# A change to a kernel

A Trainium2 kernel in Tile for eight cores. Each change is traced through the code before it is run; then its result is given, and at the end why.

## The inputs

From the reference program:

~~~python
kernel_name = 'mk_macaron_d1_jaxref_r4_3ccc56'
~~~

The reference program's inputs, by name, type and shape, before any split over the cores:

~~~text
L0_attn_x: bfloat16 [8, 512, 256]
L0_attn_wq_w: bfloat16 [256, 256]
L0_attn_wk_w: bfloat16 [256, 256]
L0_attn_wv_w: bfloat16 [256, 256]
L0_attn_q_norm_w: bfloat16 [256]
L0_attn_k_norm_w: bfloat16 [256]
L0_attn_alpha_w: bfloat16 [1, 16384]
L0_attn_theta_w: bfloat16 [1, 16384]
L0_attn_eta_w: bfloat16 [1, 16384]
L0_attn_mem_w0: bfloat16 [512, 256]
L0_attn_mem_w1: bfloat16 [256, 512]
L0_attn_mem_ln_w: bfloat16 [256]
L0_ffn_router_w: bfloat16 [256, 8]
L0_ffn_router_b: bfloat16 [8]
L0_ffn_sw1: bfloat16 [256, 512]
L0_ffn_sb1: bfloat16 [512]
L0_ffn_sw2: bfloat16 [512, 256]
L0_ffn_sb2: bfloat16 [256]
L0_ffn_rw1: bfloat16 [8, 256, 512]
L0_ffn_rb1: bfloat16 [8, 512]
L0_ffn_rw2: bfloat16 [8, 512, 256]
L0_ffn_rb2: bfloat16 [8, 256]
~~~

## The kernel

This version passes the check below.

~~~python
from concourse import mybir
from concourse.masks import make_identity
BF = mybir.dt.bfloat16
F32 = mybir.dt.float32
I32 = mybir.dt.int32
ALU = mybir.AluOpType
ACT = mybir.ActivationFunctionType
AX = mybir.AxisListType.X
G8 = [list(range(8))]
AXES = ("core_a", "core_b", "hbm")
NCH = 8
MAGIC = 1585592812.0 + 30000.0
RP, RQ, RC = 3.335, 5.0016, 0.375
def input_shard_spec():
    return {
        "L0_attn_x": (AXES, None, None),
        "L0_attn_mem_w0": (AXES, None),
        "L0_attn_mem_w1": (None, AXES),
    }
def kernel(tc, ins, outs):
    nc = tc.nc
    out = outs[0]
    I = lambda n: ins["L0_" + n][:]
    V, S, P, T = nc.vector, nc.scalar, nc.gpsimd, nc.tensor
    with tc.sbuf_pool(name="const", bufs=1) as cp, tc.sbuf_pool(name="wk", bufs=1) as wk, \
            tc.sbuf_pool(name="wk2", bufs=2) as wk2, tc.sbuf_pool(name="sm", bufs=2) as sm, \
            tc.psum_pool(name="ps", bufs=1) as pp:
        UPT = ["hps", "ysum"]
        def ct(shape, dt, name):
            return cp.tile(shape, dt, name=name)
        X0 = ct([128, 4, 256], BF, "X0")
        nc.sync.dma_start(out=X0[:], in_=I("attn_x")[0].rearrange("(j p) d -> p j d", p=128))
        warm = ct([128, 1], F32, "warm")
        V.memset(warm[:], 0.0)
        S.activation(warm[:], warm[:], ACT.Gelu)
        rw = ct([128, 2, 8], BF, "rw")
        nc.sync.dma_start(out=rw[:], in_=I("ffn_router_w").rearrange("(k p) e -> p k e", p=128))
        rbr = ct([1, 8], BF, "rbr")
        nc.sync.dma_start(out=rbr[:], in_=I("ffn_router_b").unsqueeze(0))
        b1raw = ct([36, 128], BF, "b1raw")
        b2 = ct([9, 256], BF, "b2")
        nc.sync.dma_start(out=b1raw[0:32], in_=I("ffn_rb1").rearrange("e (m p) -> (e m) p", p=128))
        nc.scalar.dma_start(out=b1raw[32:36], in_=I("ffn_sb1").rearrange("(m p) -> m p", p=128))
        nc.scalar.dma_start(out=b2[0:8], in_=I("ffn_rb2"))
        nc.scalar.dma_start(out=b2[8:9], in_=I("ffn_sb2").unsqueeze(0))
        w1 = [ct([128, 2, 512], BF, f"w1_{e}") for e in range(9)]
        w2 = [ct([128, 4, 256], BF, f"w2_{e}") for e in range(9)]
        wraw = {nm: ct([128, 2, 256], BF, f"w{nm}raw") for nm in ("q", "k", "v")}
        m0raw = ct([64, 256], BF, "m0raw")
        m1raw = ct([128, 2, 64], BF, "m1raw")
        aw = ct([128, 3, 256], BF, "aw")
        nraw = ct([1, 2, 256], BF, "nraw")
        lnraw = ct([2, 128], BF, "lnraw")
        def load_w(nm):
            nc.sync.dma_start(out=wraw[nm][:], in_=I(f"attn_w{nm}_w").rearrange("(k p) h -> p k h", p=128))
        for e in range(9):
            s1 = I("ffn_rw1")[e] if e < 8 else I("ffn_sw1")
            s2 = I("ffn_rw2")[e] if e < 8 else I("ffn_sw2")
            nc.sync.dma_start(out=w1[e][:], in_=s1.rearrange("(k p) h -> p k h", p=128))
            nc.sync.dma_start(out=w2[e][:], in_=s2.rearrange("(k p) h -> p k h", p=128))
            if e == 1:
                for i, nm in enumerate(("alpha", "eta", "theta")):
                    for h in range(2):
                        nc.scalar.dma_start(out=aw[64 * h:64 * h + 64, i, :], in_=I(f"attn_{nm}_w")[0].rearrange("(n d) -> n d", d=256))
                nc.scalar.dma_start(out=nraw[:, 0, :], in_=I("attn_q_norm_w").unsqueeze(0))
                nc.scalar.dma_start(out=nraw[:, 1, :], in_=I("attn_k_norm_w").unsqueeze(0))
                nc.scalar.dma_start(out=lnraw[:], in_=I("attn_mem_ln_w").rearrange("(k p) -> k p", p=128))
            if e == 4:
                load_w("k")
                load_w("v")
            if e == 6:
                nc.sync.dma_start(out=m0raw[:], in_=I("attn_mem_w0"))
                nc.sync.dma_start(out=m1raw[:], in_=I("attn_mem_w1").rearrange("(k p) h -> p k h", p=128))
        load_w("q")
        ident = ct([128, 128], BF, "ident")
        make_identity(nc, ident[:])
        onesD = ct([128, 128], BF, "onesD")
        V.memset(onesD[:], 1.0 / 256)
        onesf = ct([128, 128], F32, "onesf")
        V.memset(onesf[:], 1.0)
        ones1 = ct([1, 128], BF, "ones1")
        V.memset(ones1[:], 1.0)
        hm = ct([128, 2, 128], F32, "hm")
        V.memset(hm[:], 0.0)
        V.memset(hm[0:64, 0, :], 1.0)
        V.memset(hm[64:128, 1, :], 1.0)
        mhalf = ct([128, 1], F32, "mhalf")
        V.memset(mhalf[:], -0.5)
        phalf = ct([128, 1], F32, "phalf")
        V.memset(phalf[:], 0.5)
        def rsq(dst, src, scale, eps, n):
            tmp = sm.tile([128, n], F32, name=f"rsq{n}")
            V.tensor_scalar(out=tmp[:], in0=src, scalar1=scale, scalar2=eps, op0=ALU.mult, op1=ALU.add)
            P.tensor_tensor(out=dst, in0=tmp[:], in1=mhalf[:].broadcast_to((128, n)), op=ALU.pow)
        class Cyc:
            def __init__(self, tags):
                self.tags, self.i = tags, 0
            def __call__(self, shape, dt, name):
                self.i += 1
                return pp.tile(shape, dt, name=name, tag=self.tags[self.i % len(self.tags)])
        pro_up, pro_dn = Cyc(["bu0", "bu1", "hps", "ysum"]), Cyc(["bd", "yp0", "yp1", "misc"])
        def tp(dst, src, k, m, q=pro_dn):
            t_ = q([128, 512], BF, "tpp")
            T.transpose(t_[0:m, 0:k], src, ident[0:k, 0:k])
            V.tensor_copy(dst, t_[0:m, 0:k])
        b1 = ct([128, 36], F32, "b1")
        wT = {nm: ct([128, 2, 256], BF, f"w{nm}T") for nm in ("q", "k", "v")}
        lnM = ct([128, 2], F32, "lnM0")
        nbc = ct([128, 2, 256], F32, "nbc")
        Wb = wk2.tile([128, 512], BF, name="Wb")
        M = wk2.tile([128, 512], F32, name="M")
        def prep_w(nm):
            for a in range(2):
                t_ = pro_dn([128, 256], BF, "tpp")
                for b in range(2):
                    T.transpose(t_[:, 128 * b:128 * b + 128], wraw[nm][:, b, 128 * a:128 * a + 128], ident[:])
                V.tensor_copy(wT[nm][:, a, :], t_[:])
        def prep_misc():
            tp(lnM[:], lnraw[:], 2, 128)
            nps = pro_dn([128, 512], F32, "nps")
            T.matmul(nps[:], lhsT=ones1[:], rhs=nraw[:].rearrange("o a d -> o (a d)"), start=True, stop=True)
            V.tensor_copy(nbc[:].rearrange("p a d -> p (a d)"), nps[:])
        def prep_mem():
            for k in range(2):
                tp(Wb[:, 64 * k:64 * k + 64], m0raw[:, 128 * k:128 * k + 128], 64, 128)
                dupw = sm.tile([128, 2, 64], BF, name="dupw")
                P.tensor_copy(dupw[:], m1raw[:, k, :].unsqueeze(1).broadcast_to((128, 2, 64)))
                tp(Wb[:, 256 + 128 * k:384 + 128 * k], dupw[:].rearrange("p a b -> p (a b)"), 128, 128)
            P.tensor_copy(Wb[:, 128:256], m1raw[:].rearrange("p a b -> p (a b)"))
            P.tensor_copy(M[:], Wb[:])
        xTs = ct([128, 4, 2, 128], BF, "xTs")
        wE = [ct([128, 9], F32, f"wE{j}") for j in range(4)]
        def ln_a(X):
            st = sm.tile([128, 6], F32, name="st")
            V.bn_stats(out=st[:], in_=X)
            mv = sm.tile([128, 2], F32, name="mv")
            V.bn_aggr(out=mv[:], in_=st[:])
            rstd = sm.tile([128, 1], F32, name="rstd")
            rsq(rstd[:], mv[:, 1:2], 1.0, 1e-5, 1)
            return mv, rstd
        def ln_b(X, mv, rstd):
            nmr = sm.tile([128, 1], F32, name="nmr")
            V.scalar_tensor_tensor(out=nmr[:], in0=mv[:, 0:1], scalar=-1.0, in1=rstd[:], op0=ALU.mult, op1=ALU.mult)
            hi = sm.tile([128, 256], BF, name="hi")
            V.tensor_scalar(out=hi[:], in0=X, scalar1=rstd[:], scalar2=nmr[:], op0=ALU.mult, op1=ALU.add)
            return nmr, hi
        def pre(j, X, acc, up, dn):
            mv, rstd = ln_a(X)
            yield
            nmr, hi = ln_b(X, mv, rstd)
            xf = wk.tile([128, 256], F32, name="xf")
            P.tensor_scalar(out=xf[:], in0=X, scalar1=rstd[:], scalar2=nmr[:], op0=ALU.mult, op1=ALU.add)
            lo = wk.tile([128, 256], BF, name="lo")
            P.tensor_tensor(out=lo[:], in0=xf[:], in1=hi[:], op=ALU.subtract)
            yield
            tp_ = up([128, 4, 128], BF, "tpx")
            for k in range(2):
                T.transpose(tp_[:, k, :], hi[:, 128 * k:128 * k + 128], ident[:])
            for k in range(2):
                T.transpose(tp_[:, 2 + k, :], lo[:, 128 * k:128 * k + 128], ident[:])
            S.copy(xTs[:, j], tp_[:, 0:2])
            xl = wk.tile([128, 2, 128], BF, name="xl")
            V.tensor_copy(xl[:], tp_[:, 2:4])
            yield
            lgp = dn([128, 8], F32, "lgp")
            for k in range(2):
                T.matmul(lgp[:], lhsT=xTs[:, j, k, :], rhs=rw[:, k, :], start=(k == 0), stop=False)
            for k in range(2):
                T.matmul(lgp[:], lhsT=xl[:, k, :], rhs=rw[:, k, :], start=False, stop=False)
            T.matmul(lgp[:], lhsT=ones1[:], rhs=rbr[:], start=False, stop=True)
            yield
            lg = sm.tile([128, 8], F32, name="lg")
            V.tensor_copy(lg[:], lgp[:])
            mx = sm.tile([128, 8], F32, name="mx")
            V.max(out=mx[:], in_=lg[:])
            d = sm.tile([128, 8], F32, name="d")
            V.tensor_scalar(out=d[:], in0=lg[:], scalar1=mx[:, 0:1], scalar2=None, op0=ALU.subtract)
            yield
            th = sm.tile([128, 8], F32, name="th")
            S.activation(th[:], d[:], ACT.Tanh, scale=0.5)
            yield
            den = sm.tile([128, 8], F32, name="den")
            V.tensor_scalar(out=den[:], in0=th[:], scalar1=-1.0, scalar2=1.0, op0=ALU.mult, op1=ALU.add)
            V.reciprocal(den[:], den[:])
            ex = sm.tile([128, 8], F32, name="ex")
            V.scalar_tensor_tensor(out=ex[:], in0=th[:], scalar=1.0, in1=den[:], op0=ALU.add, op1=ALU.mult)
            sme = sm.tile([128, 1], F32, name="sme")
            V.reduce_sum(out=sme[:], in_=ex[:], axis=AX)
            V.tensor_scalar(out=sme[:], in0=sme[:], scalar1=2.0, scalar2=None, op0=ALU.mult)
            V.reciprocal(sme[:], sme[:])
            V.scalar_tensor_tensor(out=ex[:], in0=lg[:], scalar=mx[:, 1:2], in1=ex[:], op0=ALU.is_ge, op1=ALU.mult)
            w = wE[j]
            V.memset(w[:, 8:9], 0.5)
            V.tensor_scalar(out=w[:, 0:8], in0=ex[:], scalar1=sme[:], scalar2=None, op0=ALU.mult)
            wb = sm.tile([128, 9], BF, name="wb")
            V.tensor_copy(wb[:], w[:])
            yield
            wTp = dn([128, 128], BF, "wTp")
            T.transpose(wTp[0:9, :], wb[:], ident[:])
            wTs = sm.tile([9, 128], BF, name="wTs")
            V.tensor_copy(wTs[:], wTp[0:9, :])
            yield
            bp = dn([128, 256], F32, "bp")
            T.matmul(bp[:], lhsT=wTs[:], rhs=b2[:], start=True, stop=True)
            V.tensor_tensor(out=acc, in0=bp[:], in1=X, op=ALU.add)
            yield
        def up_u(j, e, up, tag):
            u_ = up([128, 4, 128], F32, "up")
            for m in range(4):
                for k in range(2):
                    T.matmul(u_[:, m, :], lhsT=w1[e][:, k, 128 * m:128 * m + 128], rhs=xTs[:, j, k, :], start=(k == 0), stop=(k == 1))
            h1 = wk2.tile([128, 4, 128], BF, name="h1", tag=tag)
            for m in range(4):
                S.activation(h1[:, m, :], u_[:, m, :], ACT.Gelu, bias=b1[:, 4 * e + m:4 * e + m + 1])
            return h1
        def dn_u(e, h1, dn):
            d_ = dn([128, 256], F32, "dn")
            for m in range(4):
                T.matmul(d_[:], lhsT=h1[:, m, :], rhs=w2[e][:, m, :], start=(m == 0), stop=(m == 3))
            return d_
        def acc_u(j, e, d_, acc, fin):
            V.scalar_tensor_tensor(out=(fin if e == 8 else acc), in0=d_[:], scalar=wE[j][:, e:e + 1], in1=acc, op0=ALU.mult, op1=ALU.add)
        def experts(j, acc, fin, up, dn, tag="h1"):
            h1 = up_u(j, 0, up, tag)
            for e in range(9):
                yield "P"
                hn = up_u(j, e + 1, up, tag) if e < 8 else None
                d_ = dn_u(e, h1, dn)
                h1 = hn
                yield "D"
                acc_u(j, e, d_, acc, fin)
        def run(g):
            for _ in g:
                pass
        nrm_all = [ct([128, 8, 2], F32, f"nrm{t}") for t in range(NCH)]
        dln_all = [ct([128, 8, 2], F32, f"dln{t}") for t in range(NCH)]
        kk_all = [ct([128, 2048], BF, f"kka{t}") for t in range(NCH)]
        kT_all = [t_[:, 0:1024].rearrange("p (k R n) -> p k R n", k=2, R=8) for t_ in kk_all]
        ktm_all = [t_[:, 1024:2048].rearrange("p (b d) -> p b d", b=4) for t_ in kk_all]
        yr = [ct([128, 8, 128], BF, f"yr{t}") for t in range(2)]
        dyT_all = [ct([128, 2, 8, 64], BF, f"dyTa{t}") for t in range(2)]
        dytm_all = [ct([128, 4, 256], BF, f"dytma{t}") for t in range(2)]
        sc_all = [ct([128, 8, 4], F32, f"sc_all{j}") for j in range(4)]
        fW0 = ct([128, 2, 8, 64], BF, "fW0")
        fW1 = ct([128, 4, 256], BF, "fW1")
        fX = [kk_all[j][:].rearrange("p (R d) -> p R d", R=8) for j in range(4)]
        shared = [t_[:] for t_ in nrm_all + dln_all + kk_all + yr + dyT_all + dytm_all + sc_all + [fW0, fW1]]
        X1 = ct([128, 4, 256], F32, "X1")
        ktm = ct([128, 4, 256], BF, "ktm")
        kTo = ct([128, 8, 2, 64], BF, "kTo")
        VK = ct([128, 8, 2, 64], F32, "VK")
        qtm = ct([128, 4, 256], F32, "qtm")
        qT = ct([128, 4, 2, 128], BF, "qT")
        xn2Ts = ct([128, 4, 2, 128], BF, "xn2Ts")
        beta = ct([128, 8], F32, "beta")
        eta = ct([128, 8], F32, "eta")
        cth = ct([128, 8], F32, "cth")
        with tc.collective(replica_groups=G8, shared_outs=shared, sems=70) as cc:
            semi = [0]
            def bc(dst, src, acq, **kw):
                s_ = cc.sems[semi[0]]
                semi[0] += 1
                n = cc.remote_dma_broadcast_einops(dst, src, remote_sem=s_, **kw)
                cc.wait_inc(s_, n, acquire=[acq])
            def rms_a(nm, j, dn):
                ps = dn([128, 256], F32, "pj")
                for k in range(2):
                    T.matmul(ps[:], lhsT=xn2Ts[:, j, k, :], rhs=wT[nm][:, k, :], start=(k == 0), stop=(k == 1))
                th = wk.tile([128, 256], F32, name="pth")
                S.activation(th[:], ps[:], ACT.Tanh, scale=0.5)
                return ps, th
            def rms_b(ps, th):
                u = sm.tile([128, 256], F32, name="pu_")
                V.scalar_tensor_tensor(out=u[:], in0=th[:], scalar=1.0, in1=ps[:], op0=ALU.add, op1=ALU.mult)
                return u
            def rms_c(u):
                ms = sm.tile([128, 1], F32, name="ms")
                jk = wk.tile([128, 256], BF, name="junk")
                S.activation(jk[:], u[:], ACT.Square, accum_out=ms[:])
                return ms
            def rms_d(ms):
                r = sm.tile([128, 1], F32, name="pr")
                rsq(r[:], ms[:], 1.0 / 256, 4e-6, 1)
                return r
            def rms_e(widx, r, u, dst):
                V.scalar_tensor_tensor(out=dst, in0=u[:], scalar=r[:], in1=nbc[:, widx, :], op0=ALU.mult, op1=ALU.mult)
            def kv_block(j, up, dn):
                X = X1[:, j, :]
                mv, rstd = ln_a(X)
                yield "XD"
                nmr, hi = ln_b(X, mv, rstd)
                yield "P"
                tp_ = up([128, 2, 128], BF, "tpx2")
                for k in range(2):
                    T.transpose(tp_[:, k, :], hi[:, 128 * k:128 * k + 128], ident[:])
                S.copy(xn2Ts[:, j], tp_[:])
                yield "D"
                dots = sm.tile([128, 3], F32, name="dots")
                for i in range(3):
                    junk = sm.tile([128, 256], BF, name="junk2")
                    V.scalar_tensor_tensor(out=junk[:], in0=hi[:], scalar=1.0, in1=aw[:, i, :], op0=ALU.mult, op1=ALU.mult, accum_out=dots[:, i:i + 1])
                yield "P"
                ps, th = rms_a("k", j, dn)
                yield "XD"
                u = rms_b(ps, th)
                yield "P"
                ms = rms_c(u)
                kps = up([128, 512], F32, "kps")
                dps = kps[:, 256:262].rearrange("p (a b) -> p a b", b=3)
                for h in range(2):
                    T.matmul(dps[:, h, :], lhsT=hm[:, h, :], rhs=dots[:], start=True, stop=True)
                ps = kps[:, 0:256].rearrange("p (a b) -> p a b", b=128)
                for k in range(2):
                    for kk in range(2):
                        T.matmul(ps[:, k, :], lhsT=wT["v"][:, kk, 128 * k:128 * k + 128], rhs=xn2Ts[:, j, kk, :], start=(kk == 0), stop=(kk == 1))
                th = wk.tile([128, 2, 128], F32, name="vth")
                S.activation(th[:], ps, ACT.Tanh, scale=0.5)
                yield "XD"
                r = rms_d(ms)
                sc = sm.tile([128, 2, 3], F32, name="sc")
                V.tensor_copy(sc[:], dps)
                scs = sm.tile([128, 2, 2], F32, name="scs")
                V.tensor_copy(scs[:], sc[:, :, 0:2])
                bc(sc_all[j][:], scs[:].rearrange("p h i -> p (h i)"), sc_all[j][:], repeat="R p f -> S p R f")
                vv = wk.tile([128, 2, 128], F32, name="vv")
                V.scalar_tensor_tensor(out=vv[:], in0=th[:], scalar=1.0, in1=ps, op0=ALU.add, op1=ALU.mult)
                yield "XD"
                rms_e(1, r, u, ktm[:, j, :])
                for h in range(2):
                    t = 2 * j + h
                    bc(ktm_all[t], ktm[64 * h:64 * h + 64, j, :], ktm_all[t], repeat="R (a b) f -> S (R a) b f", sizes=dict(b=4))
                yield "P"
                t_ = up([128, 2, 128], BF, "tpk")
                for k in range(2):
                    T.transpose(t_[:, k, :], ktm[:, j, 128 * k:128 * k + 128], ident[:])
                S.copy(kTo[:, 2 * j:2 * j + 2].rearrange("p c k n -> p k c n"), t_[:].rearrange("p k (c n) -> p k c n", n=64))
                yield "XD"
                for h in range(2):
                    t = 2 * j + h
                    bc(kT_all[t], kTo[:, t], kT_all[t], repeat="R p k f -> S p k R f")
                for k in range(2):
                    V.scalar_tensor_tensor(out=VK[:, 2 * j:2 * j + 2, k, :], in0=vv[:, k, :].rearrange("p (c n) -> p c n", n=64), scalar=0.5, in1=kTo[:, 2 * j:2 * j + 2, k, :], op0=ALU.mult, op1=ALU.subtract)
                be = sm.tile([128, 4], F32, name="be")
                V.reduce_sum(out=be[:], in_=sc_all[j][:].rearrange("p R c -> p c R"), axis=AX)
                yield "P"
                tht = sm.tile([128, 4], F32, name="tht")
                S.activation(tht[:], be[:], ACT.Tanh, scale=0.5 / 8)
                tht2 = sm.tile([128, 2], F32, name="tht2")
                S.activation(tht2[:], sc[:, :, 2], ACT.Tanh, scale=0.5)
                yield "XD"
                tv = tht[:].rearrange("p (h i) -> p i h", i=2)
                V.tensor_scalar(out=beta[:, 2 * j:2 * j + 2], in0=tv[:, 0], scalar1=-0.5, scalar2=0.5, op0=ALU.mult, op1=ALU.add)
                V.tensor_scalar(out=eta[:, 2 * j:2 * j + 2], in0=tv[:, 1], scalar1=0.5, scalar2=0.5, op0=ALU.mult, op1=ALU.add)
                c0 = 0.5 * 0.01 * 2.0 / 131072.0
                V.tensor_scalar(out=cth[:, 2 * j:2 * j + 2], in0=tht2[:], scalar1=c0, scalar2=c0, op0=ALU.mult, op1=ALU.add)
            def q_block(j, up, dn):
                ps, th = rms_a("q", j, dn)
                yield "XD"
                u = rms_b(ps, th)
                yield "P"
                ms = rms_c(u)
                yield "XD"
                r = rms_d(ms)
                yield "XD"
                rms_e(0, r, u, qtm[:, j, :])
                qb = sm.tile([128, 256], BF, name="qb")
                V.tensor_copy(qb[:], qtm[:, j, :])
                P.tensor_tensor(out=qtm[:, j, :], in0=qtm[:, j, :], in1=X1[:, j, :], op=ALU.add)
                yield "P"
                t_ = up([128, 2, 128], BF, "tpq")
                for k in range(2):
                    T.transpose(t_[:, k, :], qb[:, 128 * k:128 * k + 128], ident[:])
                S.copy(qT[:, j], t_[:])
            class Thread:
                def __init__(self, gens):
                    self.gens, self.i, self.kind = gens, 0, None
                    self.win = -1
                    self.fresh()
                def fresh(self):
                    if self.i < len(self.gens):
                        self.g, self.kind, self.need = self.gens[self.i]
                    else:
                        self.g, self.kind, self.need = None, None, None
                def ready(self, cls=None):
                    if self.g is None or (self.need is not None and not done[self.need]):
                        return False
                    if "X" in self.kind and self.win == cur[0]:
                        return False
                    return cls is None or cls in self.kind
                def step(self):
                    self.win = cur[0]
                    try:
                        self.kind = next(self.g)
                        self.need = None
                    except StopIteration:
                        done[self.i_name()] = True
                        self.i += 1
                        self.fresh()
                def i_name(self):
                    return self.names[self.i]
            done = {}
            cur = [0]
            def window():
                cur[0] += 1
            def thread(items):
                for n, _, _, _ in items:
                    done.setdefault(n, False)
                th_ = Thread.__new__(Thread)
                th_.names = [n for n, _, _, _ in items]
                Thread.__init__(th_, [(g, k, need) for _, g, k, need in items])
                return th_
            def pump(th_, cls=None, n=1):
                for _ in range(n):
                    if not th_.ready(cls):
                        return
                    th_.step()
            def finish(name, *ths):
                while not done[name]:
                    window()
                    for th_ in ths:
                        if not done[name]:
                            pump(th_)
            bg_up, bg_dn, bg_k = Cyc(["bu0"]), Cyc(["bd"]), Cyc(["bu1"])
            def blk(j):
                return X1[:, j, :]
            man = tc.manual_schedule()
            man.__enter__()
            pres = [pre(j, X0[:, j, :], blk(j), pro_up, pro_dn) for j in range(4)]
            tp(b1[:], b1raw[:], 36, 128)
            for _ in range(3):
                next(pres[0])
            next(pres[1])
            run(pres[0])
            def chain(gs):
                for g in gs:
                    yield from g
            plist = chain(pres[1:])
            E0 = experts(0, blk(0), blk(0), pro_up, pro_dn, "h1")
            E1 = experts(1, blk(1), blk(1), pro_up, pro_dn, "h1b")
            next(E0)
            for e in range(9):
                for _ in range(2):
                    try:
                        next(E0)
                    except StopIteration:
                        pass
                for _ in range(4):
                    next(plist, None)
                if e == 2:
                    next(E1)
                if e > 2:
                    next(E1)
                    next(E1)
                if e == 3:
                    prep_misc()
                if e == 6:
                    prep_w("k")
                if e == 7:
                    prep_w("v")
                if e == 8:
                    prep_mem()
            K0 = kv_block(0, pro_up, pro_dn)
            for _ in K0:
                next(E1, None)
            run(E1)
            run(plist)
            prep_w("q")
            Et = thread([("f2", experts(2, blk(2), blk(2), bg_up, bg_dn), "P", None), ("f3", experts(3, blk(3), blk(3), bg_up, bg_dn), "P", None)])
            Kt = thread([("k1", kv_block(1, bg_k, bg_k), "D", None), ("q0", q_block(0, bg_k, bg_k), "P", None),
                         ("k2", kv_block(2, bg_k, bg_k), "D", "f2"), ("q1", q_block(1, bg_k, bg_k), "P", None),
                         ("q2", q_block(2, bg_k, bg_k), "P", None), ("k3", kv_block(3, bg_k, bg_k), "D", "f3"),
                         ("q3", q_block(3, bg_k, bg_k), "P", None)])
            epsr = ct([2, 64], BF, "epsr")
            ones2b = ct([2, 128], BF, "ones2b")
            V.memset(ones2b[:], 1.0)
            eh = 1e-6
            import struct
            bits = struct.unpack("<I", struct.pack("<f", eh))[0]
            hi_ = struct.unpack("<f", struct.pack("<I", bits & 0xFFFF0000))[0]
            V.memset(epsr[:], eh - hi_)
            V.memset(epsr[0:1], hi_)
            E = None
            Sx = lnS = None
            clip = None
            HAs = hps = None
            def b2_(a):
                return a.unsqueeze(1).broadcast_to((128, 2, 64))
            def st64(n):
                return wk.tile([128, 64], F32, name=n)
            for t in range(NCH):
                be_ = beta[:, t:t + 1]
                et_ = eta[:, t:t + 1]
                ct_ = cth[:, t:t + 1]
                last = t == NCH - 1
                kTt = kT_all[t]
                if t == 0:
                    hps = pp.tile([128, 512], F32, name="hps", tag="hps")
                    for h in range(2):
                        for k in range(2):
                            T.matmul(hps[64 * h:64 * h + 64, 0:256], lhsT=Wb[:, 64 * k:64 * k + 64], rhs=kTt[:, k, 4 * h:4 * h + 4, :].rearrange("p b n -> p (b n)"), start=(k == 0), stop=(k == 1))
                    Hc = hps[:, 0:256]
                else:
                    Hs = wk2.tile([128, 256], F32, name="Hs")
                    V.scalar_tensor_tensor(out=Hs[:], in0=hps[:, 256:512], scalar=clip[:], in1=HAs[:], op0=ALU.mult, op1=ALU.add)
                    Hc = Hs[:]
                    Wn = wk2.tile([128, 512], BF, name="Wb")
                    V.scalar_tensor_tensor(out=Wn[:, 256:512], in0=gp[:, 256:512], scalar=clip[:], in1=A[:, 256:512], op0=ALU.mult, op1=ALU.add)
                tT = wk2.tile([128, 256], F32, name="tT")
                S.activation(tT[:], Hc, ACT.Tanh, scale=0.5)
                uT = wk2.tile([128, 256], BF, name="uT")
                V.scalar_tensor_tensor(out=uT[:], in0=tT[:], scalar=1.0, in1=Hc, op0=ALU.add, op1=ALU.mult)
                W1T = Wb if t == 0 else Wn
                ysend = wk2.tile([128, 8, 2, 64], BF, name="ysend")
                yps = []
                for h in range(2):
                    yp = pp.tile([128, 2, 256], F32, name=f"yp{h}", tag=f"yp{h}")
                    yps.append(yp)
                    for k in range(2):
                        T.matmul(yp[:, k, :], lhsT=W1T[64 * h:64 * h + 64, 256 + 128 * k:384 + 128 * k], rhs=uT[64 * h:64 * h + 64, :], start=True, stop=True)
                if t > 0:
                    cG = wk2.tile([128, 512], F32, name="cG")
                    S.activation(cG[:, 0:256], gp[:, 0:256], ACT.Copy, scale=clip[:])
                for h in range(2):
                    o_ = ysend[:, 4 * h:4 * h + 4].rearrange("p b k n -> p k b n")
                    i_ = yps[h][:].rearrange("p k (b n) -> p k b n", n=64)
                    if h == 0:
                        S.mul(o_, i_, 0.5)
                    else:
                        V.tensor_scalar(out=o_, in0=i_, scalar1=0.5, scalar2=None, op0=ALU.mult)
                bc(yr[t % 2][:], ysend[:].rearrange("p b k n -> p b (k n)"), yr[t % 2][:], rearrange="R p S f -> S p R f")
                if t > 0:
                    V.tensor_tensor(out=Wn[:, 0:256], in0=A[:, 0:256], in1=cG[:, 0:256], op=ALU.add)
                    lnN = sm.tile([128, 2], F32, name="lnN")
                    V.scalar_tensor_tensor(out=lnN[:], in0=red[:], scalar=clip[:], in1=lnA[:], op0=ALU.mult, op1=ALU.add)
                    lnSn = sm.tile([128, 2], F32, name="lnSn")
                    if E is None:
                        V.tensor_scalar(out=lnSn[:], in0=red[:], scalar1=clip[:], scalar2=None, op0=ALU.mult)
                    else:
                        V.scalar_tensor_tensor(out=lnSn[:], in0=red[:], scalar=clip[:], in1=lnE[:], op0=ALU.mult, op1=ALU.add)
                    lnS, Wb, lnM = lnSn, Wn, lnN
                hps2 = pp.tile([128, 512], F32, name="hps2", tag="hps")
                Hp = hps2[:, 0:256]
                kv = kTt.rearrange("p k R (a b) -> p k b (R a)", b=4)
                for b in range(4):
                    for k in range(2):
                        T.matmul(hps2[:, 64 * b:64 * b + 64], lhsT=kv[:, k, b], rhs=Wb[:, 64 * k:64 * k + 64], start=(k == 0), stop=(k == 1))
                sps = pp.tile([128, 512], F32, name="sps", tag="misc")
                S1, S2, S3 = sps[:, 0:64], sps[:, 64:128], sps[:, 128:192]
                T.matmul(S1, lhsT=ones2b[:], rhs=epsr[:], start=True, stop=False)
                t2 = wk2.tile([128, 256], F32, name="t2")
                S.activation(t2[:], Hp, ACT.Tanh, scale=0.5)
                Hsb = wk2.tile([128, 256], F32, name="Hsb")
                S.copy(Hsb[:], Hp)
                cln = sm.tile([128, 2], F32, name="cln")
                V.tensor_scalar(out=cln[:], in0=lnM[:], scalar1=ct_, scalar2=None, op0=ALU.mult)
                L2 = sm.tile([128, 2], F32, name="L2")
                V.tensor_tensor(out=L2[:], in0=cln[:], in1=lnM[:], op=ALU.mult)
                ncln = sm.tile([128, 2], F32, name="ncln")
                V.tensor_scalar(out=ncln[:], in0=cln[:], scalar1=-1.0, scalar2=None, op0=ALU.mult)
                LA = wk.tile([128, 2, 64], F32, name="LA")
                L2b = wk.tile([128, 2, 128], BF, name="L2b")
                cVK = wk.tile([128, 2, 64], F32, name="cVK")
                for k in range(2):
                    V.tensor_scalar(out=LA[:, k, :], in0=VK[:, t, k, :], scalar1=cln[:, k:k + 1], scalar2=None, op0=ALU.mult)
                    S.activation(L2b[:, k, :], onesD[:], ACT.Copy, scale=L2[:, k:k + 1])
                if t > 0:
                    S.activation(cG[:, 256:512], gp[:, 256:512], ACT.Copy, scale=clip[:])
                    Mn = wk2.tile([128, 512], F32, name="M")
                    P.tensor_tensor(out=Mn[:], in0=A[:], in1=cG[:], op=ALU.add)
                    if E is None:
                        Sn = cG
                    else:
                        Sn = wk2.tile([128, 512], F32, name="Sn")
                        P.tensor_tensor(out=Sn[:], in0=E[:], in1=cG[:], op=ALU.add)
                    Sx, M = Sn, Mn
                sg = wk2.tile([128, 256], F32, name="sg")
                V.tensor_scalar(out=sg[:], in0=t2[:], scalar1=0.5, scalar2=0.5, op0=ALU.mult, op1=ALU.add)
                htm = wk2.tile([128, 4, 2, 64], BF, name="htm")
                sgv = sg[:].rearrange("p (b n) -> p b n", n=64)
                Hpv = Hsb[:].rearrange("p (b n) -> p b n", n=64)
                V.tensor_tensor(out=htm[:, :, 0, :], in0=sgv, in1=Hpv, op=ALU.mult)
                window()
                pump(Et, "D")
                pump(Et, "P")
                pump(Kt, None, 2)
                pump(Et, "D")
                ysum = pp.tile([128, 512], F32, name="ysum", tag="ysum")
                for r_ in range(8):
                    T.matmul(ysum[:, 0:128], lhsT=ident[:], rhs=yr[t % 2][:, r_, :], start=(r_ == 0), stop=(r_ == 7))
                yv = ysum[:, 0:128].rearrange("p (k n) -> p k n", k=2)
                y2 = wk.tile([128, 2, 64], BF, name="y2")
                S.activation(y2[:], yv, ACT.Square)
                lay = wk.tile([128, 2, 64], BF, name="lay")
                V.tensor_tensor(out=lay[:], in0=LA[:], in1=yv, op=ALU.mult)
                T.matmul(S1, lhsT=onesD[:], rhs=y2[:, 0, :], start=False, stop=False)
                T.matmul(S1, lhsT=onesD[:], rhs=y2[:, 1, :], start=False, stop=True)
                for k in range(2):
                    T.matmul(S2, lhsT=L2b[:, k, :], rhs=y2[:, k, :], start=(k == 0), stop=(k == 1))
                for k in range(2):
                    T.matmul(S3, lhsT=onesD[:], rhs=lay[:, k, :], start=(k == 0), stop=(k == 1))
                L2y = wk.tile([128, 2, 64], F32, name="L2y")
                for k in range(2):
                    S.activation(L2y[:, k, :], yv[:, k, :], ACT.Copy, scale=L2[:, k:k + 1])
                S.activation(cVK[:], VK[:, t], ACT.Copy, scale=ct_)
                window()
                pump(Et, "P")
                pump(Kt, "P")
                z0, q1, q2, q3, r = map(st64, ("z0", "q1", "q2", "q3", "r"))
                V.tensor_scalar(out=z0[:].bitcast(I32), in0=S1.bitcast(I32), scalar1=-0.5, scalar2=MAGIC, op0=ALU.mult, op1=ALU.add)
                V.tensor_tensor(out=q1[:], in0=z0[:], in1=z0[:], op=ALU.mult)
                V.scalar_tensor_tensor(out=q2[:], in0=q1[:], scalar=-1.0 / (RC * RC), in1=S1, op0=ALU.mult, op1=ALU.mult)
                V.scalar_tensor_tensor(out=q3[:], in0=q2[:], scalar=RP, in1=q2[:], op0=ALU.add, op1=ALU.mult)
                V.scalar_tensor_tensor(out=r[:], in0=q3[:], scalar=RQ, in1=z0[:], op0=ALU.add, op1=ALU.mult)
                p_, r2, q_, r3, t_ = map(st64, ("p_", "r2", "q_", "r3", "t_"))
                u1 = wk.tile([128, 2, 64], F32, name="u1")
                u2 = wk.tile([128, 2, 64], F32, name="u2")
                V.tensor_tensor(out=p_[:], in0=r[:], in1=S2, op=ALU.mult)
                V.tensor_tensor(out=r2[:], in0=r[:], in1=r[:], op=ALU.mult)
                P.tensor_tensor(out=u2[:], in0=LA[:], in1=b2_(r[:]), op=ALU.mult)
                V.tensor_tensor(out=q_[:], in0=p_[:], in1=S3, op=ALU.subtract)
                V.tensor_tensor(out=r3[:], in0=r2[:], in1=r[:], op=ALU.mult)
                V.tensor_tensor(out=u1[:], in0=L2y[:], in1=b2_(r2[:]), op=ALU.mult)
                V.tensor_tensor(out=t_[:], in0=q_[:], in1=r3[:], op=ALU.mult)
                V.tensor_tensor(out=u1[:], in0=u2[:], in1=u1[:], op=ALU.subtract)
                v_ = wk.tile([128, 2, 64], F32, name="v_")
                V.tensor_tensor(out=v_[:], in0=b2_(t_[:]), in1=yv, op=ALU.mult)
                dyT = wk.tile([128, 2, 64], BF, name="dyT")
                V.tensor_tensor(out=dyT[:], in0=v_[:], in1=u1[:], op=ALU.add)
                dva, dma = dyT_all[t % 2], dytm_all[t % 2]
                bc(dva[:], dyT[:], dva[:], repeat="R p k f -> S p k R f")
                tpd = pp.tile([128, 512], BF, name="tpd", tag="misc")
                for k in range(2):
                    T.transpose(tpd[0:64, 128 * k:128 * k + 128], dyT[:, k, :], ident[:])
                dytm = wk.tile([64, 256], BF, name="dytm")
                S.copy(dytm[:], tpd[0:64, 0:256])
                bc(dma[:], dytm[:], dma[:], repeat="R (a b) f -> S (R a) b f", sizes=dict(b=4))
                a_ = wk2.tile([128, 4, 64], F32, name="a_")
                V.scalar_tensor_tensor(out=a_[:], in0=sgv, scalar=1.0, in1=htm[:, :, 0, :], op0=ALU.subtract, op1=ALU.mult)
                ds = wk2.tile([128, 4, 64], F32, name="ds")
                P.tensor_tensor(out=ds[:], in0=sgv, in1=a_[:], op=ALU.subtract)
                P.tensor_copy(htm[:, :, 1, :], htm[:, :, 0, :])
                A = wk2.tile([128, 512], F32, name="A")
                lnA = sm.tile([128, 2], F32, name="lnA")
                if t == 0:
                    E = lnE = None
                    S.activation(A[:], M[:], ACT.Copy, scale=be_)
                    V.tensor_scalar(out=lnA[:], in0=lnM[:], scalar1=be_, scalar2=None, op0=ALU.mult)
                else:
                    E = wk.tile([128, 512], F32, name="E")
                    lnE = sm.tile([128, 2], F32, name="lnE")
                    S.activation(E[:], Sx[:], ACT.Copy, scale=et_)
                    V.tensor_scalar(out=lnE[:], in0=lnS[:], scalar1=et_, scalar2=None, op0=ALU.mult)
                    V.scalar_tensor_tensor(out=A[:], in0=M[:], scalar=be_, in1=E[:], op0=ALU.mult, op1=ALU.add)
                    V.scalar_tensor_tensor(out=lnA[:], in0=lnM[:], scalar=be_, in1=lnE[:], op0=ALU.mult, op1=ALU.add)
                window()
                pump(Et, "D")
                pump(Et, "P")
                pump(Kt, None, 2)
                if not last:
                    if t % 2 == 1:
                        finish("k%d" % (t // 2 + 1), Kt, Et)
                    kTn = kT_all[t + 1]
                    hps = pp.tile([128, 512], F32, name="hps", tag="hps")
                    def hmm(src, c):
                        for h in range(2):
                            for k in range(2):
                                T.matmul(hps[64 * h:64 * h + 64, c:c + 256], lhsT=src[:, 64 * k:64 * k + 64], rhs=kTn[:, k, 4 * h:4 * h + 4, :].rearrange("p b n -> p (b n)"), start=(k == 0), stop=(k == 1))
                    Ab = wk2.tile([128, 128], BF, name="Ab")
                    V.tensor_copy(Ab[:], A[:, 0:128])
                    hmm(Ab, 0)
                    HAs = wk2.tile([128, 256], F32, name="HAs")
                    S.copy(HAs[:], hps[:, 0:256])
                yh = wk.tile([128, 2, 64], F32, name="yh")
                V.tensor_tensor(out=yh[:], in0=b2_(r[:]), in1=yv, op=ALU.mult)
                dsend = sm.tile([128, 2], F32, name="dsend")
                e1 = wk.tile([128, 2, 64], F32, name="e1")
                for k in range(2):
                    V.scalar_tensor_tensor(out=e1[:, k, :], in0=yh[:, k, :], scalar=ncln[:, k:k + 1], in1=cVK[:, k, :], op0=ALU.mult, op1=ALU.add)
                for k in range(2):
                    e2 = wk.tile([128, 64], F32, name="e2")
                    V.scalar_tensor_tensor(out=e2[:], in0=e1[:, k, :], scalar=1.0, in1=yh[:, k, :], op0=ALU.mult, op1=ALU.mult, accum_out=dsend[:, k:k + 1])
                dhp = pp.tile([128, 2, 256], F32, name="dhp", tag="yp0")
                dh = dhp[:, 0, :].rearrange("p (b n) -> p b n", n=64)
                dv = dva[:].rearrange("p k R (a b) -> p k b (R a)", b=4)
                for b in range(4):
                    for k in range(2):
                        T.matmul(dh[:, b, :], lhsT=dv[:, k, b], rhs=Wb[:, 128 + 64 * k:192 + 64 * k], start=(k == 0), stop=(k == 1))
                dH = wk2.tile([128, 4, 64], BF, name="dH")
                V.tensor_tensor(out=dH[:], in0=dh, in1=ds[:], op=ALU.mult)
                bc(dln_all[t][:], dsend[:], dln_all[t][:], repeat="R p f -> S p R f")
                gp = pp.tile([128, 512], F32, name="gp", tag="ysum")
                nsend = sm.tile([128, 2], F32, name="nsend")
                jk = wk2.tile([128, 256], BF, name="gjunk")
                for k in range(2):
                    for b in range(4):
                        T.matmul(gp[:, 128 + 64 * k:192 + 64 * k], lhsT=dma[:, b, 128 * k:128 * k + 128], rhs=htm[:, b, 0, :], start=(b == 0), stop=(b == 3))
                S.activation(jk[:, 128:256], gp[:, 128:256], ACT.Square, accum_out=nsend[:, 0:1])
                for k in range(2):
                    for b in range(4):
                        T.matmul(gp[:, 64 * k:64 * k + 64], lhsT=ktm_all[t][:, b, 128 * k:128 * k + 128], rhs=dH[:, b, :], start=(b == 0), stop=(b == 3))
                S.activation(jk[:, 0:128], gp[:, 0:128], ACT.Square, accum_out=nsend[:, 1:2])
                bc(nrm_all[t][:], nsend[:], nrm_all[t][:], repeat="R p f -> S p R f")
                if not last:
                    Gb = wk2.tile([128, 128], BF, name="Gb")
                    V.tensor_copy(Gb[:], gp[:, 0:128])
                red = sm.tile([128, 2], F32, name="red")
                V.reduce_sum(out=red[:], in_=dln_all[t][:].rearrange("p R c -> p c R"), axis=AX)
                dq = sm.tile([128, 1], F32, name="dq")
                dqj = sm.tile([128, 2], F32, name="dqj")
                V.scalar_tensor_tensor(out=dqj[:], in0=red[:], scalar=1.0, in1=red[:], op0=ALU.mult, op1=ALU.mult, accum_out=dq[:])
                if not last:
                    hmm(Gb, 256)
                tps = pp.tile([128, 32], F32, name="tps", tag="misc")
                T.matmul(tps[:, 16:17], lhsT=onesf[:], rhs=dq[:], start=True, stop=True)
                T.matmul(tps[:, 0:16], lhsT=onesf[:], rhs=nrm_all[t][:].rearrange("p R c -> p (R c)"), start=True, stop=True)
                for b in range(4):
                    T.matmul(gp[:, 256:512], lhsT=htm[:, b].rearrange("p a n -> p (a n)"), rhs=dma[:, b, :], start=(b == 0), stop=(b == 3))
                window()
                pump(Et, "D")
                pump(Et, "P")
                pump(Kt, "P")
                tot = sm.tile([128, 1], F32, name="tot")
                V.reduce_sum(out=tot[:], in_=tps[:, 0:17], axis=AX)
                P.tensor_tensor(out=tot[:], in0=tot[:], in1=phalf[:], op=ALU.pow)
                V.tensor_scalar(out=tot[:], in0=tot[:], scalar1=1e-6, scalar2=1.0, op0=ALU.add, op1=ALU.max)
                clip = sm.tile([128, 1], F32, name="clip")
                V.reciprocal(clip[:], tot[:])
            finish("q3", Kt, Et)
            Wn = wk2.tile([128, 512], BF, name="Wb")
            V.scalar_tensor_tensor(out=Wn[:], in0=gp[:], scalar=clip[:], in1=A[:], op0=ALU.mult, op1=ALU.add)
            lnN = sm.tile([128, 2], F32, name="lnN")
            V.scalar_tensor_tensor(out=lnN[:], in0=red[:], scalar=clip[:], in1=lnA[:], op0=ALU.mult, op1=ALU.add)
            Wb, lnM = Wn, lnN
            bc(fW0[:], Wb[:, 0:128].rearrange("p (k n) -> p k n", k=2), fW0[:], repeat="R p k f -> S p k R f")
            bc(fW1[:], Wb[0:64, 256:512], fW1[:], repeat="R (a b) f -> S (R a) b f", sizes=dict(b=4))
            lnd = wk.tile([128, 2, 128], F32, name="lnd")
            lnp = pp.tile([128, 512], F32, name="lnp", tag="misc")
            for k in range(2):
                V.tensor_scalar(out=lnd[:, k, :], in0=ident[:], scalar1=lnM[:, k:k + 1], scalar2=None, op0=ALU.mult)
                T.matmul(lnp[:, 128 * k:128 * k + 128], lhsT=onesf[:], rhs=lnd[:, k, :], start=True, stop=True)
            lnb = wk.tile([128, 256], F32, name="lnb")
            V.tensor_copy(lnb[:], lnp[:, 0:256])
            w0v = fW0[:].rearrange("p k R (a b) -> p k b (R a)", b=4)
            t_up, t_dn = Cyc(["bu0", "bu1", "hps"]), Cyc(["bd", "yp0", "yp1"])
            r_ps = Cyc(["misc", "ysum"])
            X2 = qtm
            def read(j):
                hp = r_ps([128, 4, 128], F32, "hq")
                for b in range(4):
                    for k in range(2):
                        T.matmul(hp[:, b, :], lhsT=w0v[:, k, b], rhs=qT[:, j, k, :], start=(k == 0), stop=(k == 1))
                th = wk2.tile([128, 4, 128], F32, name="qth")
                S.activation(th[:], hp[:], ACT.Tanh, scale=0.5)
                yield
                uq = wk2.tile([128, 4, 128], BF, name="uq")
                V.scalar_tensor_tensor(out=uq[:], in0=th[:], scalar=1.0, in1=hp[:], op0=ALU.add, op1=ALU.mult)
                yq = r_ps([128, 256], F32, "yq")
                for b in range(4):
                    T.matmul(yq[:], lhsT=uq[:, b, :], rhs=fW1[:, b, :], start=(b == 0), stop=(b == 3))
                yield
                jk = wk.tile([128, 256], BF, name="junk")
                ms = sm.tile([128, 1], F32, name="ms")
                S.activation(jk[:], yq[:], ACT.Square, accum_out=ms[:])
                ysb = wk.tile([128, 256], F32, name="ysb")
                V.tensor_tensor(out=ysb[:], in0=yq[:], in1=lnb[:], op=ALU.mult)
                yield
                rq = rms_d(ms)
                yield
                V.scalar_tensor_tensor(out=X2[:, j, :], in0=ysb[:], scalar=rq[:], in1=qtm[:, j, :], op0=ALU.mult, op1=ALU.add)
                yield
                yield from pre(j, X2[:, j, :], blk(j), r_ps, r_ps)
            rd = [read(j) for j in range(4)]
            run(rd[0])
            for j in range(4):
                xo = sm.tile([128, 256], BF, name="xo")
                for i, _ in enumerate(experts(j, blk(j), xo[:], t_up, t_dn)):
                    if j < 3 and i % 2:
                        next(rd[j + 1], None)
                        next(rd[j + 1], None)
                if j < 3:
                    run(rd[j + 1])
                bc(fX[j], xo[:], fX[j], repeat="R p f -> S p R f")
                nc.sync.dma_start(out=out[:, 128 * j:128 * j + 128, :].rearrange("R p d -> p R d"), in_=fX[j])
            man.__exit__(None, None, None)
~~~

## The check

Each version is built for the chip and then run in the instruction-level simulator with its race detector on. The run must end, and the outputs must be finite and agree with the reference within bounds. A version can fail by a data race, a semaphore race, a deadlock, NaN or inf, wrong values, a read of memory that it has not written, or a refusal by the build. The simulator fills memory that was never written with NaN and refuses most reads of bytes that still belong to an earlier tile. Tile gives a tile its slot at its first write; tiles of one tag take their slots in the order in which the code first writes them, while other ready work may be reordered; a deadlock over slots is found when the kernel is built.

## Change 1, to the kernel above

~~~diff
--- before.py
+++ after.py
@@ -40,9 +40,9 @@
         b1raw = ct([36, 128], BF, "b1raw")
         b2 = ct([9, 256], BF, "b2")
         nc.sync.dma_start(out=b1raw[0:32], in_=I("ffn_rb1").rearrange("e (m p) -> (e m) p", p=128))
-        nc.scalar.dma_start(out=b1raw[32:36], in_=I("ffn_sb1").rearrange("(m p) -> m p", p=128))
-        nc.scalar.dma_start(out=b2[0:8], in_=I("ffn_rb2"))
-        nc.scalar.dma_start(out=b2[8:9], in_=I("ffn_sb2").unsqueeze(0))
+        nc.sync.dma_start(out=b1raw[32:36], in_=I("ffn_sb1").rearrange("(m p) -> m p", p=128))
+        nc.sync.dma_start(out=b2[0:8], in_=I("ffn_rb2"))
+        nc.sync.dma_start(out=b2[8:9], in_=I("ffn_sb2").unsqueeze(0))
         w1 = [ct([128, 2, 512], BF, f"w1_{e}") for e in range(9)]
         w2 = [ct([128, 4, 256], BF, f"w2_{e}") for e in range(9)]
         wraw = {nm: ct([128, 2, 256], BF, f"w{nm}raw") for nm in ("q", "k", "v")}
@@ -58,19 +58,18 @@
             s2 = I("ffn_rw2")[e] if e < 8 else I("ffn_sw2")
             nc.sync.dma_start(out=w1[e][:], in_=s1.rearrange("(k p) h -> p k h", p=128))
             nc.sync.dma_start(out=w2[e][:], in_=s2.rearrange("(k p) h -> p k h", p=128))
-            if e == 1:
-                for i, nm in enumerate(("alpha", "eta", "theta")):
-                    for h in range(2):
-                        nc.scalar.dma_start(out=aw[64 * h:64 * h + 64, i, :], in_=I(f"attn_{nm}_w")[0].rearrange("(n d) -> n d", d=256))
-                nc.scalar.dma_start(out=nraw[:, 0, :], in_=I("attn_q_norm_w").unsqueeze(0))
-                nc.scalar.dma_start(out=nraw[:, 1, :], in_=I("attn_k_norm_w").unsqueeze(0))
-                nc.scalar.dma_start(out=lnraw[:], in_=I("attn_mem_ln_w").rearrange("(k p) -> k p", p=128))
             if e == 4:
                 load_w("k")
                 load_w("v")
             if e == 6:
+                nc.sync.dma_start(out=nraw[:, 0, :], in_=I("attn_q_norm_w").unsqueeze(0))
+                nc.sync.dma_start(out=nraw[:, 1, :], in_=I("attn_k_norm_w").unsqueeze(0))
+                nc.sync.dma_start(out=lnraw[:], in_=I("attn_mem_ln_w").rearrange("(k p) -> k p", p=128))
                 nc.sync.dma_start(out=m0raw[:], in_=I("attn_mem_w0"))
                 nc.sync.dma_start(out=m1raw[:], in_=I("attn_mem_w1").rearrange("(k p) h -> p k h", p=128))
+        for i, nm in enumerate(("alpha", "eta", "theta")):
+            for h in range(2):
+                nc.sync.dma_start(out=aw[64 * h:64 * h + 64, i, :], in_=I(f"attn_{nm}_w")[0].rearrange("(n d) -> n d", d=256))
         load_w("q")
         ident = ct([128, 128], BF, "ident")
         make_identity(nc, ident[:])
@@ -427,47 +426,46 @@
             man.__enter__()
             pres = [pre(j, X0[:, j, :], blk(j), pro_up, pro_dn) for j in range(4)]
             tp(b1[:], b1raw[:], 36, 128)
-            for _ in range(3):
-                next(pres[0])
-            next(pres[1])
-            run(pres[0])
             def chain(gs):
                 for g in gs:
                     yield from g
-            plist = chain(pres[1:])
+            plist = chain(pres[2:])
             E0 = experts(0, blk(0), blk(0), pro_up, pro_dn, "h1")
             E1 = experts(1, blk(1), blk(1), pro_up, pro_dn, "h1b")
+            for i in range(3):
+                next(pres[0])
+                next(pres[1])
             next(E0)
+            for i in range(8):
+                next(pres[0], None)
+                next(pres[1], None)
+            next(E1)
+            K0, K1 = kv_block(0, pro_up, pro_dn), kv_block(1, pro_up, pro_dn)
             for e in range(9):
-                for _ in range(2):
-                    try:
-                        next(E0)
-                    except StopIteration:
-                        pass
-                for _ in range(4):
-                    next(plist, None)
-                if e == 2:
-                    next(E1)
-                if e > 2:
-                    next(E1)
-                    next(E1)
-                if e == 3:
+                next(E0, None)
+                next(plist, None)
+                next(E0, None)
+                next(E1, None)
+                next(plist, None)
+                next(E1, None)
+                if e == 5:
+                    prep_w("k")
+                if e == 6:
+                    prep_w("v")
+                if e == 7:
                     prep_misc()
-                if e == 6:
-                    prep_w("k")
-                if e == 7:
-                    prep_w("v")
                 if e == 8:
                     prep_mem()
-            K0 = kv_block(0, pro_up, pro_dn)
-            for _ in K0:
-                next(E1, None)
+            next(K0, None)
+            run(E0)
             run(E1)
             run(plist)
+            for _ in K0:
+                next(K1, None)
+            run(K1)
             prep_w("q")
             Et = thread([("f2", experts(2, blk(2), blk(2), bg_up, bg_dn), "P", None), ("f3", experts(3, blk(3), blk(3), bg_up, bg_dn), "P", None)])
-            Kt = thread([("k1", kv_block(1, bg_k, bg_k), "D", None), ("q0", q_block(0, bg_k, bg_k), "P", None),
-                         ("k2", kv_block(2, bg_k, bg_k), "D", "f2"), ("q1", q_block(1, bg_k, bg_k), "P", None),
+            Kt = thread([("q0", q_block(0, bg_k, bg_k), "P", None), ("k2", kv_block(2, bg_k, bg_k), "D", "f2"), ("q1", q_block(1, bg_k, bg_k), "P", None),
                          ("q2", q_block(2, bg_k, bg_k), "P", None), ("k3", kv_block(3, bg_k, bg_k), "D", "f3"),
                          ("q3", q_block(3, bg_k, bg_k), "P", None)])
             epsr = ct([2, 64], BF, "epsr")
@@ -657,7 +655,7 @@
                 pump(Et, "P")
                 pump(Kt, None, 2)
                 if not last:
-                    if t % 2 == 1:
+                    if t in (3, 5):
                         finish("k%d" % (t // 2 + 1), Kt, Et)
                     kTn = kT_all[t + 1]
                     hps = pp.tile([128, 512], F32, name="hps", tag="hps")
@@ -774,8 +772,7 @@
             for j in range(4):
                 xo = sm.tile([128, 256], BF, name="xo")
                 for i, _ in enumerate(experts(j, blk(j), xo[:], t_up, t_dn)):
-                    if j < 3 and i % 2:
-                        next(rd[j + 1], None)
+                    if j < 3:
                         next(rd[j + 1], None)
                 if j < 3:
                     run(rd[j + 1])
~~~

### Trace

1. The hunks, in order.
   - Loads of `b1raw[32:36]` and `b2` move from the scalar queue to sync.
   - `nraw` and `lnraw` loads move to sync at `e == 6`. `aw` loads move to sync after the weight loop.
   - The prologue now steps `pres[0]` and `pres[1]` alternately and primes `E0` and `E1`. `plist` covers `pres[2:]`. Tags involved: `wk` `xf`, `lo`, `xl`; `sm` pairs; PSUM `pro_up` and `pro_dn`.
   - The expert loop gives `E0`, `E1` and `plist` two steps each per trip. `prep_w` moves to e=5 and 6, `prep_misc` to 7, `prep_mem` stays at 8.
   - `K0` and `K1` are interleaved after the loop, using `wk` `pth`, `vth`, `vv`, `junk` and many `sm` tags.
   - `k1` leaves `Kt`, and `finish` runs for `t in (3, 5)`.
   - In the tail, `rd[j + 1]` advances one step per expert yield.

2. Loads. Does any consumer now precede its load? `b1raw` and `b2` are loaded before `tp(b1[:], ...)` in program order. `nraw` and `lnraw` are read first in `prep_misc`, and `aw` first in `kv_block`; all come later in the code under the same tile names. Tile orders each by its dependency on the DMA. Closed.

3. Interleaved `pre`, steps 1 and 2. `st`, `mv`, `rstd`, `nmr`, `hi` and `rsq1` live in `sm` with `bufs=2`, so two blocks fit. `lo` lives in `wk` with `bufs=1`. Trip i=1 writes lo of block 0 and then lo of block 1 on GpSimd, while `T.transpose(tp_[:, 2 + k, :], lo[...])` for block 0 comes in trip i=2. Can the second write be served? It waits on TensorE. Those transposes need only `hi`, `lo` of block 0 and the PSUM slot `bu1`, all produced earlier on Vector and GpSimd. Taken queue by queue, no cycle follows: GpSimd merely waits for TensorE.

4. `xl`, also one slot. Trip i=2 writes `xl` of block 0, then `xl` of block 1 on Vector. The second waits for block 0's `lgp` matmuls. On TensorE before them stand block 1's transposes (needing `lo` of block 1, freed as in step 3) and `up_u(0, 0)`. Slots: `pro_up` gives `bu1`, `hps`, `ysum`; `pro_dn` gives `yp0` for `b1` and `yp1` for `lgp` of block 0. None needs a Vector instruction behind the blocked copy, since `b1` and the `xTs` copies precede or run on ScalarE. It ends without a cycle on the queues.

5. Rest of `pre`. There are 9 yields; 3 trips plus 8 complete both blocks, with the last steps absorbed by `None`. `lg`, `mx`, `d`, `th`, `den`, `ex`, `sme`, `wb` and `wTs` each have two slots for two blocks. `wE[0]`, `wE[1]` and both accumulators are written before the first `acc_u`.

6. Expert loop. `E0` was primed to its first "P". Trip e=0 runs `up_u(1)`, `dn_u(0)`, then `acc_u(0)`; trip e=4 does the same with index 4; trip e=8 runs `dn_u(8)`, then `acc_u(8)` and ends. `E1` matches, with its own tag `h1b`. `plist` gets 18 steps, exactly the 9 yields of `pres[2]` and of `pres[3]`. Could `pro_dn` starve? `lgp` is allocated at steps 4 and 13. At step 4 (e=1, second place) only one `d_` is allocated before it is read; at step 13 (e=6, first place) likewise. Four tags suffice, and the `prep_w` tiles fall outside those intervals. Closed.

7. `K0` with `K1`. Numbering the steps of `kv_block` by its yields: s1 `ln_a`, s2 `ln_b`, s3 transpose, s4 `dots`, s5 `rms_a`, s6 `rms_b`, s7 `kps` and `vth`, s8 `vv`, s9 `rms_e`, s10 `kTo`, s11 `VK`, s12 `tht`, s13 `beta`. `next(K0, None)` runs s1 of `K0`; then each trip runs step n+1 of `K0` followed by step n of `K1`.
   - First trips: K0 s2, K1 s1; K0 s3, K1 s2.
   - `pth`: written at s5, read at s6. K1 s5 follows K0 s6, so the slot is free.
   - `vth`: written at s7, read at s8. K1 s7 follows K0 s8, so it is free.
   - `vv`: `vv = wk.tile([128, 2, 128], F32, name="vv")`, one slot, written at s8 on Vector. Its reader is `V.scalar_tensor_tensor(out=VK[:, ...], in0=vv[:, k, :]...)` at s11, also on Vector.

8. What order do those take? The middle trips issue: K0 s9, K1 s8; K0 s10, K1 s9; K0 s11, K1 s10. So `K1` writes its `vv` three `K0`-side steps after K0 s8 but before K0 s11 reads the old one. The second write needs the slot that only the two `VK` instructions of `K0` release. Those stand later on the same Vector queue. All of this lies inside `man = tc.manual_schedule()`, whose name and the hand-placed windows indicate that the written order is kept on an engine. The Trainium skill states that VectorE's queue is strict FIFO; with the written order kept, a blocked write there cannot be passed by the `VK` instructions. Vector waits on Vector.

9. Could reordering free it? If the scheduler pulled `VK` of `K0` ahead, its inputs `vv` and `kTo` of block 0 would be attainable: `tpk` takes a different `pro_up` tag from the second `kps`. So the cycle rests on written order being kept. In the version before the change, `K0` was interleaved only with `E1`, which has no `vv`, and the `Kt` thread ran the other blocks in sequence, so this pattern did not occur.

10. Remaining places. Broadcast count is 4×5 + 8×5 + 6 = 66 of 70 semaphores, unchanged. `finish` names `k2` at t=3 and `k3` at t=5, both still in `Kt`; `k1` is complete before the main loop. In the tail 18 single steps cover the 14 yields of `read`, and `hq` with `yq` alternate over `misc` and `ysum`, each read before its tag returns.

11. Weighing: the `vv` slot is the only place where a write awaits a later instruction of its own engine. The `lo` and `xl` waits cross engines and resolve. Under the kept order the forecast is a slot deadlock, found at the build; doubt remains over how far the scheduler may reorder.

Verdict before the run: it deadlocks (chance of passing: 14 in 100).

### Result

The version deadlocked.

~~~text
concourse.bass_interp.DeadlockException: Deadlock detected!
Tile vv_1015 (needed by I-1016, InstTensorScalarPtr from kernel.py::325) is waiting for a slot of tag 'vv' (without tag= or offset=, a tile's tag is its name) of pool 'wk' (bufs=1); all of that tag's slots are held by vv_986.
If the tiles on a line above must be live at the same time, raise bufs= for their tag or give some of them another tag.
Core 0, ins I-1021, InstTensorScalarPtr from kernel.py::285 deadlocked waiting for instruction I-1016, InstTensorScalarPtr from kernel.py::325 to start in instruction I-1021
Core 0, ins I-1022, InstRemoteDMABroadcastHostgenTriggerAnt from kernel.py::262 deadlocked waiting for instruction I-1021, InstTensorScalarPtr from kernel.py::285 to complete in instruction I-1022
Core 0, ins I-1023, InstRemoteWaitInc from kernel.py::263 deadlocked waiting for instruction I-1022, InstRemoteDMABroadcastHostgenTriggerAnt from kernel.py::262 to complete in instruction I-1023
Core 0, ins I-1024, InstRemoteDMABroadcastHostgenTriggerAnt from kernel.py::262 deadlocked waiting for instruction I-1021, InstTensorScalarPtr from kernel.py::285 to complete in instruction I-1024
Core 0, ins I-1024, InstRemoteDMABroadcastHostgenTriggerAnt from kernel.py::262 deadlocked waiting for instruction I-1023, InstRemoteWaitInc from kernel.py::263 to start in instruction I-1024
Core 0, ins I-1025, InstRemoteWaitInc from kernel.py::263 deadlocked waiting for instruction I-1024, InstRemoteDMABroadcastHostgenTriggerAnt from kernel.py::262 to complete in instruction I-1025
Core 0, ins I-1026, InstRemoteDMABroadcastHostgenTriggerAnt from kernel.py::262 deadlocked waiting for instruction I-1025, InstRemoteWaitInc from kernel.py::263 to start in instruction I-1026
Core 0, ins I-1028, InstRemoteDMABroadcastHostgenTriggerAnt from kernel.py::262 deadlocked waiting for instructio
~~~

## Trying a fix

Steps 7 and 8 found this fault. Tile `vv_1015`, wanted by I-1016 at line 325, is the `vv` of `K1`; `vv_986`, which holds the single `wk` slot, is that of `K0`. A repair can supply two slots; tag `h1b` has two of equal size, idle once `E1` ends.

~~~diff
--- before.py
+++ after.py
@@ -322,5 +322,5 @@
                 V.tensor_copy(scs[:], sc[:, :, 0:2])
                 bc(sc_all[j][:], scs[:].rearrange("p h i -> p (h i)"), sc_all[j][:], repeat="R p f -> S p R f")
-                vv = wk.tile([128, 2, 128], F32, name="vv")
+                vv = wk2.tile([128, 2, 128], F32, name="vv", tag="h1b")
                 V.scalar_tensor_tensor(out=vv[:], in0=th[:], scalar=1.0, in1=ps, op0=ALU.add, op1=ALU.mult)
                 yield "XD"
~~~

`K0` and `K1` each hold one of two slots until their `VK` instructions, and `k2` and `k3` follow in sequence. `vv` takes 1024 bytes per partition, as an `h1b` tile does, so no space is added. `run(E1)` precedes the first new `vv`. The other one-slot tiles, `pth` and `vth`, are read before their next write. A later fault, hidden by the early stop, remains possible in the main loop or tail, but none is visible. Chance of passing: 88 in 100.

The patched version passed the check.

The run confirms that two slots for `vv` remove the deadlock in the check and that no second fault was hidden; the patched version was not run on a chip. The patch cures the fault and keeps the interleaving. It ties the first `vv` writes to the release of `E1`'s `h1b` tiles. "The other one-slot tiles, `pth` and `vth`" omits `junk`, which `rms_c` writes and nothing reads.

## Why change 1 failed

One slot deadlocks when the read that releases it stands behind the waiting write on one engine that keeps written order. That comes from the message and the code; the Trainium skill's strict FIFO for VectorE agrees. Before the change `K0` ran only beside `E1`, which has no `vv`, and `Kt` ran the other blocks in sequence.

On a chip. The build stops while the instructions are being ordered, so no program exists and nothing reaches a chip.

The trace in hindsight. Steps 7 and 8 decided it. Step 8 has one wrong count, "three `K0`-side steps after K0 s8": by its own listing `K1` writes after `K0` s9, one step later; the conclusion stands.

The message settles step 9's doubt about reordering, since the next Vector instruction listed waits for the blocked write to start. Until then the kept order was a guess from the name `manual_schedule`. The queue arguments for `lo` and `xl` in steps 3 and 4 are consistent with the patched version, which keeps those lines and passes.

To carry over. When two instances of one generator are interleaved, compare their lead in steps with the distance from first write to last read of each single-slot tile. Where that write and that read stand on one engine that keeps written order, the second write must come after the first instance's last read; a last read on another engine, as for `lo` and `xl`, can still free the slot.
